# A change to a kernel

A Trainium2 kernel in raw Bass. Each change is traced through the code before it is run; then its result is given, and at the end why.

## The inputs

From the reference program:

~~~python
kernel_name = 'mk_hybrid_d1_jaxref_r8_8fa387'
~~~

The reference program's inputs, by name, type and shape:

~~~text
L0_attn_a_x: float32 [32, 256, 128]
L0_attn_a_Wq: float32 [128, 128]
L0_attn_a_bq: float32 [128]
L0_attn_a_Wk: float32 [128, 128]
L0_attn_a_bk: float32 [128]
L0_attn_a_Wv: float32 [128, 128]
L0_attn_a_bv: float32 [128]
L0_attn_a_Wa: float32 [128, 1]
L0_attn_a_ba: float32 [1]
L0_attn_a_Wb: float32 [128, 1]
L0_attn_a_bb: float32 [1]
L0_attn_a_Wg: float32 [128, 128]
L0_attn_a_bg: float32 [128]
L0_attn_a_Wo: float32 [128, 128]
L0_attn_a_bo: float32 [128]
L0_attn_b_W_in: float32 [128, 772]
L0_attn_b_conv_w: float32 [512, 4]
L0_attn_b_conv_b: float32 [512]
L0_attn_b_dt_bias: float32 [4]
L0_attn_b_A_log: float32 [4]
L0_attn_b_D: float32 [4]
L0_attn_b_norm_w: float32 [256]
L0_attn_b_W_out: float32 [256, 128]
L0_ffn_w_gate: int32 [384, 128]
L0_ffn_w_up: int32 [384, 128]
L0_ffn_w_down: int32 [128, 384]
~~~

## The kernel

This version passes the check below. Parts that the changes do not touch are left out, as marked.

~~~python
import concourse.bass as bass
from concourse import mybir
from contextlib import ExitStack
BATCH, SEQ, DIM = 32, 256, 128
HIDDEN = 384
HEADS, HEAD_DIM, STATE = 4, 64, 128
INNER = HEADS * HEAD_DIM
TAPS = 4
CHUNK = 32
PROJ = 2 * INNER + 2 * STATE + HEADS
P = 128
TILES = BATCH * SEQ // P
GROUP_TILES = 4
GROUP = GROUP_TILES * P
STREAMS = 2
PAIRS = TILES // (GROUP_TILES * STREAMS)
PAIR_COLS = STREAMS * GROUP
# ... lines 18 to 20 left out
FF_BLOCKS = HIDDEN // P
# ... lines 22 to 39 left out
def build(nc, x_in, Wq, bq, Wk, bk, Wv, bv, Wa, ba, Wb, bb, Wg, bg, Wo, bo,
          W_in, conv_w, conv_b, dt_bias, A_log, D_skip, norm_w, W_out,
          w_gate, w_up, w_down, tables, out):
    f32, f16, i32 = mybir.dt.float32, mybir.dt.float16, mybir.dt.int32
    ALU, ACT, AX = mybir.AluOpType, mybir.ActivationFunctionType, mybir.AxisListType
    ds = bass.ds
    ctx = ExitStack()
    with ctx:
        def sb(name, shape, dt=f32):
            return ctx.enter_context(nc.sbuf_tensor(name, shape, dt))
        def sem(name):
            return ctx.enter_context(nc.semaphore(name))
        def upto(n, u):
            return STREAMS * n + u + 1
        paced = []
        def pace(name):
            paced.append(sem(name))
            return paced[-1]
        x_all = sb("x_all", [P, TILES * DIM])
# ... lines 59 to 72 left out
        wout_sb = sb("wout_sb", [P, INNER_BLOCKS, DIM])
        wout_raw = sb("wout_raw", [P, INNER_BLOCKS, DIM])
# ... lines 75 to 80 left out
        aexp_row = sb("aexp_row", [P, HEADS])
        aneg_row = sb("aneg_row", [P, HEADS])
        ff_int = sb("ff_int", [P, 3, HIDDEN], i32)
        ff_raw = sb("ff_raw", [P, 3, HIDDEN])
# ... lines 85 to 91 stand in the diff
        stats = [sb(f"stats{u}", [P, GROUP_TILES, 6]) for u in U]
        mv = [sb(f"mv{u}", [P, GROUP_TILES, 2]) for u in U]
# ... lines 94 to 105 stand in the diff
        ARENA = 20 * GROUP + 64
        arena = [sb(f"arena{u}", [P, ARENA]) for u in U]
        def carver():
            at = [0]
            def carve(cols):
                a, at[0] = at[0], at[0] + cols
                assert at[0] <= ARENA, at[0]
                return [arena[u][:, a:a + cols] for u in U]
            return carve
        carve = carver()
        kb, ksq, kn, kT = carve(GROUP), carve(GROUP), carve(GROUP), carve(GROUP)
        vtok, qT, gT, xb = carve(GROUP), carve(GROUP), carve(GROUP), carve(GROUP)
        gam, LT, PT = carve(BATCHES * TRI), carve(BATCHES * TRI), carve(BATCHES * TRI)
        Tm, Rm, WT, og = carve(GROUP), carve(GROUP), carve(GROUP), carve(GROUP)
# ... lines 120 to 123 left out
        xbc = [carve(GROUP) for _ in range(CONV_BLOCKS)]
        siluz = [carve(GROUP) for _ in range(INNER_BLOCKS)]
# ... lines 126 to 129 left out
        yT = [carve(GROUP) for _ in range(INNER_BLOCKS)]
        ysq = [carve(GROUP) for _ in range(INNER_BLOCKS)]
# ... lines 132 to 139 left out
        bank = [[ctx.enter_context(nc.psum_tensor(f"bank{u}_{k}", [P, GROUP], f32)) for k in range(4)]
                for u in U]
        first_x_in, second_x_in, rest_x_in, x_out = (sem(n) for n in ("first_x_in", "second_x_in", "rest_x_in", "x_out"))
        tables_in, attn_in, later_in = sem("tables_in"), sem("attn_in"), sem("later_in")
# ... lines 144 to 151 stand in the diff
                              "w0_mm", "corr_mm", "WT_mm", "PT_mm", "OT_mm", "y_mm"))
        kb_done, v_done, ablog_done, ab_done, q_done, g_done, ksq_done, kss_done, kmax_done, kinv_done, kn_done, kT_done = (
            pace(n) for n in ("kb_done", "v_done", "ablog_done", "ab_done", "q_done", "g_done", "ksq_done", "kss_done",
                              "kmax_done", "kinv_done", "kn_done", "kT_done"))
        gam_done, LTraw_done, LT_done, w0_done, v1_done, WT_done, PT_done, og_done, xb_done = (
            pace(n) for n in ("gam_done", "LTraw_done", "LT_done", "w0_done", "v1_done",
                              "WT_done", "PT_done", "og_done", "xb_done"))
# ... lines 159 to 173 stand in the diff
            sem(n) for n in ("dt_mm", "e_done", "decay_done", "decay1_done", "dAT_mm", "back_mm")]
        ATTN_DMAS = 14
        LATER_DMAS = 8 + CONV_BLOCKS + INNER_BLOCKS + HEADS
        def tile4(ap):
            return ap.rearrange("p (t c) -> p t c", t=GROUP_TILES)
        def cols(k):
            return slice(k * P, (k + 1) * P)
# ... lines 181 to 192 left out
        def nth(n):
            return n + 1
        def taps_upto(i, r, s):
            return TAPS_ALL * i + 2 * (TAPS - 1) * (r // 2) + 2 * (s - 1) + r % 2 + 1
        def x_parts(run, i, u):
            return nth(run * (PAIRS + 1 - u) + i + 1)
        def group_cols(pair, u):
            return ds(pair * PAIR_COLS + u * GROUP, GROUP)
# ... lines 201 to 208 left out
        def _(sp):
            x_tok = x_in.rearrange("b (c p) d -> p (b c) d", p=P)
            x_sb = x_all[:, :].rearrange("p (n d) -> p n d", d=DIM)
            step = GROUP_TILES * STREAMS
            for u in U:
# ... lines 214 to 216 left out
            def load(dst, src, loaded):
                sp.dma_start(dst, src).then_inc(loaded, 16)
# ... lines 219 to 225 left out
            for dst, src in ((bab_row[:, 0:1], ba), (bab_row[:, 1:2], bb), (bk_row[:, :], bk), (bv_row[:, :], bv)):
                load(dst, row(src), attn_in)
# ... lines 228 to 237 left out
            load(ff_int[:, 0, :].rearrange("p (k d) -> p k d", d=DIM), w_gate.rearrange("(k p) d -> p k d", p=P), later_in)
            load(ff_int[:, 1, :].rearrange("p (k d) -> p k d", d=DIM), w_up.rearrange("(k p) d -> p k d", p=P), later_in)
# ... lines 240 to 254 left out
            for k in range(PAIRS):
                for u in U:
                    sp.wait_ge(x_done, upto((PHASES - 1) * PAIRS + k + 1, u))
# ... lines 258 to 261 left out
        def _(pool):
# ... lines 263 to 265 left out
            nc.gpsimd.memset(dstep[:, :], 0.0).then_inc(consts_set, 1)
            pool.wait_ge(consts_set, 4)
            def ln_rstd(k, u):
# ... lines 269 to 274 stand in the diff
                    pool.wait_ge(rest_x_in, 16 * (PAIRS - 2))
                    pool.wait_ge(second_x_in, 16)
                    pool.wait_ge(first_x_in, 16 * STREAMS)
                    pool.wait_ge(xb_done, upto(ib, v))
                    pool.wait_ge(x_done, upto(ib, v))
                    nc.gpsimd.tensor_tensor(tile4(xb[v]), tile4(x_all[:, group_cols(ib, v)]),
                                            bo_row[:, :].unsqueeze(1).broadcast_to([P, GROUP_TILES, P]),
                                            ALU.add).then_inc(xb_done, 1)
                if iu is not None:
                    ln_rstd(iu + 1, u)
                if jf is not None:
# ... lines 286 to 294 left out
            for u in U:
                ln_rstd(0, u)
# ... lines 297 to 299 left out
            with pool.Fori(0, PAIRS - 1) as i:
                attention_half(1, i, 0, i, i + 1)
                attention_half(0, i + 1, 1, i, i + 1)
# ... lines 303 to 320 stand in the diff
                    for h in range(HEADS):
                        pool.wait_ge(hgam_done[u], nth(HEADS * iu + h + 1))
                        pool.wait_ge(cb_done[u], nth(BATCHES * (iu + 1)))
                        pool.wait_ge(hy_mm[u], nth(HEADS * iu + (h - 1 if h >= 2 else 0)))
                        nc.gpsimd.tensor_tensor(score[h % 2][u], cb[u], hgam[h % 2][u], ALU.mult).then_inc(score_done[u], 1)
                    for r in range(INNER_BLOCKS):
                        pool.wait_ge(ydt_done[u], nth(INNER_BLOCKS * iu + r + 1))
                        pool.wait_ge(sz_done[u], nth(INNER_BLOCKS * (iu + 1)))
                        nc.gpsimd.tensor_tensor(yT[r][u], yT[r][u], siluz[r][u], ALU.mult).then_inc(yT_done[u], 1)
                if v is not None:
                    ln_rstd(2 * PAIRS + jf + 1, v)
                if u is not None:
# ... lines 333 to 336 left out
            with pool.Fori(0, PAIRS - 1) as i:
# ... lines 338 to 340 left out
            ffn(1)
        @block.scalar
        def _(act):
# ... lines 344 to 349 stand in the diff
                                     ACT.Copy).then_inc(T_done[u], 1)
            def R_out(u, i, level):
                act.wait_ge(R_mm[u], nth(LEVELS * i + level + 1))
                if level == 0:
                    nc.scalar.activation(Rm[u], bank[u][0][:, :], ACT.Copy).then_inc(R_done[u], 1)
                elif level < LEVELS - 1:
                    nc.scalar.activation(halves(Rm[u], level, 1), halves(bank[u][0][:, :], level, 1),
                                         ACT.Copy).then_inc(R_done[u], 1)
                else:
                    nc.scalar.activation(halves(Rm[u], level, 1), packed(bank[u][0][:, 0:GROUP // 2], level),
                                         ACT.Copy).then_inc(R_done[u], 1)
            def attention_half(u, iu, v, ib, jf):
                inverse, end, begin = iu is not None, ib is not None, jf is not None
                if end:
                    act.wait_ge(w0_mm, upto(ib + 1, v))
                    nc.scalar.activation(w0tok[v], bank[v][3][:, 0:BATCHES * P], ACT.Copy).then_inc(w0_done, 1)
                if inverse:
                    R_out(u, iu, 0)
                if end:
                    act.wait_ge(WT_mm, upto(ib + 1, v))
                    nc.scalar.activation(WT[v], bank[v][1][:, :], ACT.Copy).then_inc(WT_done, 1)
# ... lines 371 to 388 left out
                if begin:
                    act.wait_ge(q_mm, upto(jf + 1, v))
                    act.wait_ge(PT_mm, upto(jf, v))
                    nc.scalar.activation(qT[v], bank[v][3][:, :], ACT.Identity, bias=bq_col[:, :]).then_inc(q_done, 1)
                if inverse:
                    R_out(u, iu, 3)
                if begin:
                    act.wait_ge(kT_mm, upto(jf + 1, v))
                    nc.scalar.activation(kT[v], bank[v][1][:, :], ACT.Copy).then_inc(kT_done, 1)
# ... lines 398 to 403 stand in the diff
                    nc.scalar.activation(gT[v], bank[v][1][:, :], ACT.Sigmoid, bias=bg_col[:, :]).then_inc(g_done, 1)
                if inverse:
# ... lines 406 to 411 stand in the diff
                                 ACT.Copy).then_inc(W_set[0], 1)
            for u in U:
                feature_major(0, u, 3)
# ... lines 415 to 418 left out
            nc.scalar.activation(ff_raw[:, :, :], ff_int[:, :, :], ACT.Copy).then_inc(ff_float, 1)
            with act.Fori(0, PAIRS - 1) as i:
                attention_half(1, i, 0, i, i + 1)
                attention_half(0, i + 1, 1, i, i + 1)
            attention_half(1, PAIRS - 1, 0, PAIRS - 1, None)
# ... lines 424 to 430 stand in the diff
                def high_x(k, i, u):
                    act.wait_ge(xnT_done, upto(k + 1, u))
                    nc.scalar.activation(xh[u][:, :], xnT[u][:, :], ACT.Copy).then_inc(xh_done[u], 1)
                def next_x(u, i):
                    k = (2 * run + 1) * PAIRS + i + 1
                    act.wait_ge(up_mm[u], nth(FF_BLOCKS * (i + 1 + PAIRS * run)))
                    feature_major(k, u, 0)
                    if u == 0 or not (isinstance(i, int) and i == PAIRS - 1):
                        high_x(k, i + 1, u)
                def ffn_half(u, i, prev):
                    n = FF_BLOCKS * (i + PAIRS * run)
                    def gate(j):
                        act.wait_ge(gate_mm[u], nth(n + j + 1))
# ... lines 444 to 461 stand in the diff
                with act.Fori(0, PAIRS - 1) as i:
                    ffn_half(1, i, i)
                    ffn_half(0, i + 1, i)
                ffn_half(1, PAIRS - 1, PAIRS - 1)
# ... lines 466 to 468 left out
            def space_half(u, iu, v, jf):
                end, begin = u is not None, v is not None
                def first_tap(r):
                    act.wait_ge(conv_mm[v], nth(CONV_BLOCKS * jf + r + 1))
                    act.wait_ge(ydt_done[v], nth(INNER_BLOCKS * jf))
                    nc.scalar.activation(xbc[r][v], bank[v][(0, 3, 1, 0)[r]][:, :], ACT.Identity,
                                         scale=convw_sb[:, r, TAPS - 1:TAPS],
                                         bias=convb_sb[:, r:r + 1]).then_inc(conv_init[v], 1)
# ... lines 477 to 479 left out
                def silu_z(r):
                    act.wait_ge(z_mm[v], nth(INNER_BLOCKS * jf + r + 1))
# ... lines 482 to 494 left out
                if begin and v == 0:
                    act.wait_ge(back_mm, nth(jf + 1))
                    act.wait_ge(habc_mm[0], nth(HEADS * jf))
                    act.wait_ge(decay1_done, nth(jf))
                    nc.scalar.activation(decay[:, :], bank[0][2][:, 0:ROWS], ACT.Exp).then_inc(decay_done, 1)
                elif begin:
                    act.wait_ge(decay_done, nth(jf + 1))
                    act.wait_ge(habc_mm[v], nth(HEADS * jf))
                    nc.scalar.activation(decay1[:, :], decay[:, DT:2 * DT], ACT.Copy).then_inc(decay1_done, 1)
# ... lines 504 to 508 left out
                    silu_x(1)
                    first_tap(3)
                    silu_z(0)
                if end:
# ... lines 513 to 518 stand in the diff
                    for b in range(BATCHES):
                        act.wait_ge(cb_mm[v], nth(BATCHES * jf + b + 1))
                        act.wait_ge(score_done[v], nth(HEADS * jf))
                        nc.scalar.activation(cb[v][:, b * TRI:(b + 1) * TRI], bank[v][1 + b][:, 0:TRI],
                                             ACT.Copy).then_inc(cb_done[v], 1)
            space_half(None, None, 0, 0)
            space_half(0, 0, 1, 0)
            with act.Fori(0, PAIRS - 1) as i:
# ... lines 527 to 531 left out
        def _(dve):
            def stats_of(k, u, pair, behind=1):
                if not isinstance(k, int) or k >= PAIRS:
                    dve.wait_ge(x_done, upto(k - behind, u))
                for t in range(GROUP_TILES):
                    last = nc.vector.bn_stats(stats[u][:, t, :], x_all[:, ds(pair * PAIR_COLS + u * GROUP + t * P, P)])
                last.then_inc(stats_done, 1)
                dve.wait_ge(stats_done, upto(k + 1, u))
                nc.vector.memset(carrier[u][:, :], 0.0)
# ... lines 541 to 559 stand in the diff
            dve.wait_ge(consts_set, 4)
            dve.wait_ge(attn_in, 16 * ATTN_DMAS)
            def per_tile(ap):
                return ap.unsqueeze(1).broadcast_to([P, GROUP_TILES, ap.shape[-1]])
            def masked(u, i, level):
                dve.wait_ge(Z_mm[u], nth(LEVELS * i + level + 1))
                dve.wait_ge(R_mm[u], nth(LEVELS * i))
                if level == 0:
                    nc.vector.tensor_tensor(tile4(Tm[u]), tile4(bank[u][1][:, :]), per_tile(masks[0]),
                                            ALU.mult).then_inc(W_done[u], 1)
                else:
                    n = 2 ** level
                    nc.vector.tensor_tensor(
                        halves(Wlev[level][u], level, 0).rearrange("p (t q) n -> p t q n", t=GROUP_TILES),
                        bank[u][1][:, 0:GROUP // 2].rearrange("p (t q n) -> p t q n", t=GROUP_TILES, n=n),
                        halves(masks[level], level, 0).unsqueeze(1).broadcast_to([P, GROUP_TILES, P // (2 * n), n]),
                        ALU.mult).then_inc(W_done[u], 1)
            def gated(dst, u, banks):
                for b in range(BATCHES):
                    for c in range(2):
                        last = nc.vector.scalar_tensor_tensor(
                            dst[u][:, strip(b, c)], bank[u][banks[b]][:, c * SEQ:c * SEQ + SEQ - c * P],
                            tile4(ab[u])[:, 2 * b + c, 1:2], gam[u][:, strip(b, c)], ALU.mult, ALU.mult)
                return last
            def attention_half(u, iu, v, ib, jf):
                inverse, end, begin = iu is not None, ib is not None, jf is not None
                if inverse:
                    masked(u, iu, 0)
                if end:
                    dve.wait_ge(corr_mm, upto(ib + 1, v))
                    second = tile4(vtok[v])[:, 1:GROUP_TILES:2, :]
                    nc.vector.tensor_tensor(second, second,
                                            bank[v][2][:, 0:BATCHES * P].rearrange("p (b c) -> p b c", c=P),
                                            ALU.subtract).then_inc(v1_done, 1)
                if inverse:
                    masked(u, iu, 1)
                    nxt = (iu + 1) % PAIRS
                    stats_of(iu + 1, u, nxt)
# ... lines 598 to 602 left out
                if begin:
                    dve.wait_ge(ab_mm, upto(jf + 1, v))
                    nc.vector.tensor_tensor(tile4(ablog[v]), tile4(bank[v][2][:, 0:2 * GROUP_TILES]),
                                            per_tile(bab_row[:, :]), ALU.add).then_inc(ablog_done, 1)
                    dve.wait_ge(k_mm, upto(jf + 1, v))
                    nc.vector.tensor_tensor(tile4(kb[v]), tile4(bank[v][0][:, :]), per_tile(bk_row[:, :]),
# ... lines 609 to 614 stand in the diff
                    nc.vector.tensor_tensor(tile4(vtok[v]), tile4(bank[v][1][:, :]), per_tile(bv_row[:, :]),
                                            ALU.add).then_inc(v_done, 1)
                    dve.wait_ge(ksq_done, upto(jf + 1, v))
                    nc.vector.tensor_reduce(kss[v], tile4(ksq[v]), AX.X, ALU.add).then_inc(kss_done, 1)
                    dve.wait_ge(kss_done, upto(jf + 1, v))
                    nc.vector.tensor_scalar(kss[v], kss[v], 1e-24, None, ALU.max).then_inc(kmax_done, 1)
                if end:
                    dve.wait_ge(OT_mm, upto(ib + 1, v))
                    dve.wait_ge(y_mm, upto(ib, v))
                    nc.vector.tensor_tensor(og[v], bank[v][2][:, :], gT[v], ALU.mult).then_inc(og_done, 1)
                if begin:
                    dve.wait_ge(kinv_done, upto(jf + 1, v))
                    dve.wait_ge(OT_mm, upto(jf, v))
                    nc.vector.tensor_tensor(tile4(kn[v]), tile4(kb[v]),
                                            kinv[v].unsqueeze(2).broadcast_to([P, GROUP_TILES, P]),
                                            ALU.mult).then_inc(kn_done, 1)
                if inverse:
                    masked(u, iu, 4)
                if begin:
                    dve.wait_ge(abc_mm, upto(jf + 1, v))
                    for b in range(BATCHES):
                        for c in range(2):
                            last = nc.vector.tensor_tensor_scan(
                                gam[v][:, strip(b, c)], bank[v][0][:, b * SEQ + c * P:(b + 1) * SEQ],
# ... lines 639 to 645 stand in the diff
                    dve.wait_ge(G_mm, upto(jf + 1, v))
                    dve.wait_ge(corr_mm, upto(jf, v))
                    gated(LT, v, (2, 3)).then_inc(LTraw_done, 1)
                if inverse:
                    masked(u, iu, 6)
                if end:
                    dve.wait_ge(y_mm, upto(ib + 1, v))
                    dve.wait_ge(xb_done, upto(ib + 1, v))
                    nc.vector.tensor_tensor(x_all[:, group_cols(ib, v)], bank[v][0][:, :], xb[v],
                                            ALU.add).then_inc(x_done, 1)
# ... lines 656 to 661 left out
            with dve.Fori(0, PAIRS - 1) as i:
# ... lines 663 to 669 left out
            nc.vector.scalar_tensor_tensor(widest[:, :], wmin[:, :], -1.0, wmax[:, :], ALU.mult, ALU.max).then_inc(widest_step, 1)
# ... lines 671 to 676 left out
            def ffn(run):
                phase = 2 * run + 1
                def low_x(i, u):
                    dve.wait_ge(xh_done[u], x_parts(run, i, u))
                    nc.vector.tensor_tensor(xl[u][:, :], xnT[u][:, :], xh[u][:, :], ALU.subtract).then_inc(xl_done[u], 1)
                def add_residual(u, i):
                    dve.wait_ge(down_mm, upto(i + PAIRS * run + 1, u))
                    nc.vector.scalar_tensor_tensor(x_all[:, group_cols(i, u)], bank[u][3][:, :], DEQUANT,
                                                   x_all[:, group_cols(i, u)], ALU.mult, ALU.add).then_inc(x_done, 1)
                def ffn_half(u, i, prev):
                    nxt = (i + 1) % PAIRS
                    k = phase * PAIRS + i + 1
                    n = FF_BLOCKS * (i + PAIRS * run)
                    def hidden(j):
                        dve.wait_ge(silu_done[u], nth(n + j + 1))
                        dve.wait_ge(up_mm[u], nth(n + j + 1))
                        dve.wait_ge(down_mm, upto(i + PAIRS * run, u))
# ... lines 694 to 714 stand in the diff
                    ffn_half(0, i + 1, i)
                ffn_half(1, PAIRS - 1, PAIRS - 1)
                add_residual(1, PAIRS - 1)
            ffn(0)
            dve.wait_ge(later_in, 16 * LATER_DMAS)
            for k in range(INNER_BLOCKS):
                nc.vector.tensor_scalar(wout_sb[:, k, :], wout_raw[:, k, :], normw_col[:, k:k + 1], None,
                                        ALU.mult).then_inc(prep_done, 1)
            dve.wait_ge(aexp_done, 1)
            nc.vector.tensor_scalar(aneg_row[:, :], aexp_row[:, :], -1.0, None, ALU.mult).then_inc(prep_done, 1)
            def add_residual(w, it):
                dve.wait_ge(out_mm, upto(it + 1, w))
                dve.wait_ge(rms_done, upto(it + 1, w))
                for t in range(GROUP_TILES):
                    xs = x_all[:, ds(it * PAIR_COLS + w * GROUP + t * P, P)]
                    last = nc.vector.scalar_tensor_tensor(xs, bank[w][1][:, cols(t)], rms[w][:, t:t + 1], xs,
                                                          ALU.mult, ALU.add)
                last.then_inc(x_done, 1)
            def space_half(u, iu, v, jf, ended):
                end, begin, pair_dt = u is not None, v is not None, v == 0
# ... lines 735 to 740 left out
                def taps(s, *blocks):
                    for q in blocks:
                        if s == 1:
                            dve.wait_ge(conv_init[v], nth(CONV_BLOCKS * jf + q + 1))
# ... lines 745 to 748 left out
                        nc.vector.scalar_tensor_tensor(acc, src, convw_sb[:, q, TAPS - 1 - s:TAPS - s], acc,
                                                       ALU.mult, ALU.add).then_inc(tap_done[v], 1)
                def head_decay(h):
                    dve.wait_ge(habc_mm[u], nth(HEADS * iu + h + 1))
                    dve.wait_ge(score_done[u], nth(HEADS * iu + (h - 1 if h >= 2 else 0)))
                    for b in range(BATCHES):
                        for c in range(2):
                            last = nc.vector.tensor_tensor_scan(
                                hgam[h % 2][u][:, strip(b, c)], bank[u][(3, 0)[h % 2]][:, b * SEQ + c * P:(b + 1) * SEQ],
                                eye_zero[:, 0:SEQ - c * P], 0.0, ALU.mult, ALU.add)
                    last.then_inc(hgam_done[u], 1)
                def skip(r):
                    dve.wait_ge(hy_mm[u], nth(HEADS * iu + 2 * r + 2))
# ... lines 762 to 764 left out
                    nc.vector.scalar_tensor_tensor(yT[r][u], xbc[r][u], skip_col[:, r:r + 1], bank[u][1 + r][:, :],
                                                   ALU.mult, ALU.add).then_inc(ydt_done[u], 1)
                def times_dt(r):
                    dve.wait_ge(xtok_mm[v], nth(INNER_BLOCKS * jf + r + 1))
                    dve.wait_ge(hy_mm[v], nth(HEADS * jf))
# ... lines 770 to 772 left out
                    nc.vector.tensor_tensor(
                        xt[v].rearrange(by_head, t=GROUP_TILES, h=HEADS)[:, :, 2 * r:2 * r + 2, :],
                        bank[v][(2, 3)[r]][:, :].rearrange(by_head, t=GROUP_TILES, h=2),
                        dt.unsqueeze(3).broadcast_to([P, GROUP_TILES, 2, HEAD_DIM]), ALU.mult).then_inc(xt_done[v], 1)
# ... lines 777 to 806 left out
                if pair_dt:
                    for c in SERIES:
                        prior()
                        step(nc.vector.scalar_tensor_tensor(acc_dt[:, :], acc_dt[:, :], c, w2_dt[:, :], ALU.add, ALU.mult))
                    prior()
                    step(nc.vector.scalar_tensor_tensor(acc_dt[:, :], acc_dt[:, :], 1.0, w_dt[:, :], ALU.add, ALU.mult))
                    step(nc.vector.tensor_scalar(relu_dt[:, :], z_dt[:, :], 0.0, None, ALU.max))
                    prior()
                    step(nc.vector.scalar_tensor_tensor(dt_dt[:, :], acc_dt[:, :], 2.0, relu_dt[:, :], ALU.mult, ALU.add))
                    prior()
                    step(nc.vector.tensor_tensor(
                        dA_dt[:, :].rearrange("p (t h) -> p t h", h=HEADS), dt_dt[:, :].rearrange("p (t h) -> p t h", h=HEADS),
                        aneg_row[:, :].unsqueeze(1).broadcast_to([P, STREAMS * GROUP_TILES, HEADS]), ALU.mult))
# ... lines 820 to 824 left out
                if pair_dt:
                    dve.wait_ge(dAT_mm, nth(jf + 1))
                    step(nc.vector.tensor_tensor_scan(csum[:, :], keep[0:ROWS, :], bank[0][2][0:ROWS, 0:P], 0.0,
                                                      ALU.mult, ALU.add))
# ... lines 829 to 832 left out
                    step(nc.vector.tensor_tensor(step_of_chunk[:, :, 1:CHUNK], of_chunk[:, :, 1:CHUNK],
                                                 of_chunk[:, :, 0:CHUNK - 1], ALU.subtract))
# ... lines 835 to 842 left out
                if end:
                    skip(1)
                if begin:
# ... lines 846 to 855 stand in the diff
                    dve.wait_ge(rms_done, upto(iu, u))
                    nc.vector.tensor_scalar(ms[u], bank[u][2][:, 0:GROUP_TILES], 1.0 / INNER, RMS_EPS,
                                            ALU.mult, ALU.add).then_inc(ms_done, 1)
# ... lines 859 to 862 left out
            with dve.Fori(0, PAIRS - 1) as i:
# ... lines 864 to 866 left out
            add_residual(1, PAIRS - 1)
            ffn(1)
        @block.tensor
        def _(pe):
            mm = nc.tensor.matmul
            def transposes(k, u, dst):
                pe.wait_ge(xn_done, upto(k + 1, u))
                for t in range(GROUP_TILES):
                    last = nc.tensor.transpose(bank[u][dst][:, cols(t)], xn[u][:, cols(t)], ident)
                last.then_inc(tr_done, 1)
            for s in paced:
                pe.sem_inc(s, STREAMS)
            for s in (*per_pair, *(s for pair in per_stream for s in pair)):
                pe.sem_inc(s, 1)
            pe.wait_ge(tables_in, 16)
            for u in U:
                transposes(0, u, 3)
            pe.wait_ge(attn_in, 16 * ATTN_DMAS)
            def Z_of(u, i, level):
# ... lines 886 to 888 left out
                elif level == 1:
                    pe.wait_ge(W_done[u], nth(LEVELS * i + 1))
                else:
                    pe.wait_ge(T_done[u], nth((LEVELS - 2) * i + level - 1))
                for t in range(GROUP_TILES):
                    if level == 0:
                        last = nc.tensor.transpose(bank[u][1][:, cols(t)], LT[u][:, diag(t)], ident)
                    else:
                        last = mm(packed(bank[u][1][:, half_cols(t)], level), LT[u][:, diag(t)],
                                  halves(Tm[u][:, cols(t)], level, 0), start=True, stop=True)
                last.then_inc(Z_mm[u], 1)
            def T_of(u, i, level):
                pe.wait_ge(W_done[u], nth(LEVELS * i + level + 1))
                pe.wait_ge(R_done[u], nth(LEVELS * i + level))
# ... lines 903 to 905 left out
                last.then_inc(T_mm[u], 1)
            def R_of(u, i, level):
                if level == 0:
                    pe.wait_ge(W_done[u], nth(LEVELS * i + 1))
                    pe.wait_ge(x_done, upto(i, u))
                elif level < LEVELS - 1:
                    pe.wait_ge(T_done[u], nth((LEVELS - 2) * i + level))
                else:
                    pe.wait_ge(W_done[u], nth(LEVELS * (i + 1)))
                    pe.wait_ge(R_done[u], nth(LEVELS * i + level))
# ... lines 916 to 921 left out
                last.then_inc(R_mm[u], 1)
            def attention_half(u, iu, v, ib, jf):
# ... lines 924 to 926 left out
                if end:
                    pe.wait_ge(R_done[v], nth(LEVELS * (ib + 1)))
# ... lines 929 to 962 left out
                if begin:
                    pe.wait_ge(xnT_done, upto(jf + 1, v))
# ... lines 965 to 978 left out
                if end:
# ... lines 980 to 982 left out
                    else:
                        pe.wait_ge(xnT_done, upto(ib + 2, v))
# ... lines 985 to 992 left out
                if begin:
                    mm(bank[v][3][:, :], wq_sb[:, :], xnT[v][:, :], start=True, stop=True).then_inc(q_mm, 1)
# ... lines 995 to 1011 left out
                if begin:
# ... lines 1013 to 1015 left out
                    for b in range(BATCHES):
                        for c in range(2):
                            last = mm(bank[v][2 + b][:, c * SEQ:c * SEQ + SEQ - c * P], kT[v][:, cols(2 * b + c)],
# ... lines 1019 to 1023 left out
                if begin:
                    mm(bank[v][1][:, :], wg_sb[:, :], xnT[v][:, :], start=True, stop=True).then_inc(g_mm, 1)
# ... lines 1026 to 1030 left out
                if end:
# ... lines 1032 to 1034 left out
                    for t in range(GROUP_TILES):
                        last = mm(bank[v][0][:, cols(t)], og[v][:, cols(t)], wo_sb[:, :], start=True, stop=True)
# ... lines 1037 to 1043 left out
            with pe.Fori(0, PAIRS - 1) as i:
# ... lines 1045 to 1048 left out
            for n in range(3):
                for k in range(FF_BLOCKS):
                    last = nc.tensor.transpose(bank[0][1 + n][:, cols(k)], ff_raw[:, n, cols(k)], ident)
                last.then_inc(ffT_mm, 1)
            pe.wait_ge(widest_step, 3)
            pe.wait_ge(x_done, upto(PAIRS, 0))
            nc.tensor.transpose(bank[0][0][:, 0:P], widest[:, 0:1].broadcast_to([P, P]), ident).then_inc(widest_mm, 1)
# ... lines 1056 to 1062 stand in the diff
                        if exact16:
# ... lines 1064 to 1096 stand in the diff
                with pe.Fori(0, PAIRS - 1) as i:
                    ffn_half(1, i, i)
                    ffn_half(0, i + 1, i)
                ffn_half(1, PAIRS - 1, PAIRS - 1)
                down(1, PAIRS - 1)
            def ffn(run):
                for u in U:
                    pe.wait_ge(x_done, upto((2 * run + 1) * PAIRS, u))
                fits = pe.value_load(narrow[0:1, 0:1], min_val=0, max_val=1)
                with pe.If(fits > 0):
                    ffn_of(run, True)
# ... lines 1108 to 1114 stand in the diff
            for u in U:
                pe.wait_ge(x_done, upto(2 * PAIRS, u))
            pe.wait_ge(prep_done, INNER_BLOCKS + 1)
            def space_half(u, iu, v, jf):
                end, begin, pair_dt = u is not None, v is not None, v == 0
                def conv(r):
                    mm(bank[v][(0, 3, 1, 0)[r]][:, :], win_sb[:, INNER + r * P:INNER + (r + 1) * P], xnT[v][:, :],
                       start=True, stop=True).then_inc(conv_mm[v], 1)
                def gate(r):
                    pe.wait_ge(tap_done[v], nth(taps_upto(jf, 1 + r, TAPS - 1)))
                    mm(bank[v][(3, 1)[r]][:, :], win_sb[:, cols(r)], xnT[v][:, :], start=True, stop=True).then_inc(z_mm[v], 1)
                def token_major(r):
# ... lines 1127 to 1129 left out
                    elif v == 0:
# ... lines 1131 to 1135 left out
                    last.then_inc(xtok_mm[v], 1)
                def spread_decay(w, it, h):
                    if w == 0:
                        pe.wait_ge(decay_done, nth(it + 1))
                    else:
                        pe.wait_ge(decay1_done, nth(it + 1))
                    if h == 0:
                        pe.wait_ge(xt_done[w], nth(INNER_BLOCKS * (it + 1)))
                    elif h == 1:
                        pe.wait_ge(xnT_done, upto(2 * PAIRS + it + 2, w))
                    else:
                        pe.wait_ge(hgam_done[w], nth(HEADS * it + h - 1))
# ... lines 1148 to 1152 left out
                    last.then_inc(habc_mm[w], 1)
                def head_output(h):
# ... lines 1155 to 1165 left out
                    last.then_inc(hy_mm[u], 1)
                if pair_dt:
                    pe.wait_ge(ms_done, upto(jf, 0))
                    for w in U:
                        pe.wait_ge(xnT_done, upto(2 * PAIRS + jf + 1, w))
# ... lines 1171 to 1177 left out
                if begin:
                    pe.wait_ge(xnT_done, upto(2 * PAIRS + jf + 1, v))
# ... lines 1180 to 1185 left out
                if begin:
                    pe.wait_ge(x_done, upto(2 * PAIRS + jf, v))
# ... lines 1188 to 1217 left out
                if begin:
# ... lines 1219 to 1222 left out
                    for b in range(BATCHES):
# ... lines 1224 to 1231 left out
                        last.then_inc(cb_mm[v], 1)
# ... lines 1233 to 1261 left out
~~~

## The check

Each version is built for the chip and then run in the instruction-level simulator with its race detector on. The run must end, and the outputs must be finite and agree with the reference within bounds. A version can fail by a data race, a semaphore race, a deadlock, NaN or inf, wrong values, a read of memory that it has not written, or a refusal by the build. The simulator fills memory that was never written with NaN and refuses most reads of bytes that still belong to an earlier tile.

## Change 1, to the kernel above

~~~diff
--- before.py
+++ after.py
@@ -85,7 +85,6 @@
         gateT, upT = sb("gateT", [P, HIDDEN]), sb("upT", [P, HIDDEN])
         downT = sb("downT", [P, FF_BLOCKS, DIM])
         gate16, up16 = sb("gate16", [P, HIDDEN], f16), sb("up16", [P, HIDDEN], f16)
-        down16 = sb("down16", [P, FF_BLOCKS, DIM], f16)
         wmax, wmin, widest, widest_all = (sb(n, [P, 1]) for n in ("wmax", "wmin", "widest", "widest_all"))
         narrow = sb("narrow", [P, 1], i32)
         U = range(STREAMS)
@@ -94,12 +93,12 @@
         carrier = [sb(f"carrier{u}", [P, 1]) for u in U]
         var_eps = [sb(f"var_eps{u}", [P, GROUP_TILES]) for u in U]
         rstd = [sb(f"rstd{u}", [P, GROUP_TILES]) for u in U]
+        shift = [sb(f"shift{u}", [P, GROUP_TILES]) for u in U]
         xn = [sb(f"xn{u}", [P, GROUP]) for u in U]
         xnT = [sb(f"xnT{u}", [P, GROUP]) for u in U]
         ff = [sb(f"ff{u}", [P, 2 * FF_BLOCKS, GROUP]) for u in U]
         silu_g = [ff[u][:, 0:FF_BLOCKS, :] for u in U]
         xh, xl = ([sb(f"{n}{u}", [P, GROUP], f16) for u in U] for n in ("xh", "xl"))
-        hh, hl = ([sb(f"{n}{u}", [P, FF_BLOCKS, GROUP], f16) for u in U] for n in ("hh", "hl"))
         hidT = [ff[u][:, FF_BLOCKS:, :] for u in U]
         assert LEVELS - 1 == 2 * FF_BLOCKS
         Wlev = [None] + [[ff[u][:, k, :] for u in U] for k in range(LEVELS - 1)]
@@ -144,8 +143,9 @@
         widest_step, widest_mm, narrow_set = sem("widest_step"), sem("widest_mm"), sem("narrow_set")
         consts_set, ff_float, ffT_mm, ffT_done, aexp_done, prep_done = (
             sem("consts_set"), sem("ff_float"), sem("ffT_mm"), sem("ffT_done"), sem("aexp_done"), sem("prep_done"))
-        stats_done, mv_done, var_done, rstd_done, xn_done, tr_done, xnT_done, x_done = (
-            pace(n) for n in ("stats_done", "mv_done", "var_done", "rstd_done", "xn_done", "tr_done", "xnT_done", "x_done"))
+        stats_done, mv_done, var_done, rstd_done, shift_done, xn_done, tr_done, xnT_done, x_done = (
+            pace(n) for n in ("stats_done", "mv_done", "var_done", "rstd_done", "shift_done", "xn_done", "tr_done",
+                              "xnT_done", "x_done"))
         down_mm = pace("down_mm")
         k_mm, v_mm, ab_mm, q_mm, g_mm, kT_mm, abc_mm, G_mm, w0_mm, corr_mm, WT_mm, PT_mm, OT_mm, y_mm = (
             pace(n) for n in ("k_mm", "v_mm", "ab_mm", "q_mm", "g_mm", "kT_mm", "abc_mm", "G_mm",
@@ -159,15 +159,15 @@
         ms_mm, out_mm, ms_done, rms_done = (pace(n) for n in ("ms_mm", "out_mm", "ms_done", "rms_done"))
         Z_mm, T_mm, R_mm, W_done, T_done, R_done = ([sem(f"{n}{u}") for u in U] for n in
                                                     ("Z_mm", "T_mm", "R_mm", "W_done", "T_done", "R_done"))
-        xh_done, xl_done, gate_mm, up_mm, silu_done, hid_done, hh_done, hl_done = ([sem(f"{n}{u}") for u in U] for n in (
-            "xh_done", "xl_done", "gate_mm", "up_mm", "silu_done", "hid_done", "hh_done", "hl_done"))
+        xh_done, xl_done, gate_mm, up_mm, silu_done, hid_done = ([sem(f"{n}{u}") for u in U] for n in (
+            "xh_done", "xl_done", "gate_mm", "up_mm", "silu_done", "hid_done"))
         conv_mm, z_mm, xtok_mm, cb_mm, habc_mm, hy_mm = ([sem(f"{n}{u}") for u in U] for n in (
             "conv_mm", "z_mm", "xtok_mm", "cb_mm", "habc_mm", "hy_mm"))
         conv_init, tap_done, xbc_done, sz_done, xt_done, cb_done = ([sem(f"{n}{u}") for u in U] for n in (
             "conv_init", "tap_done", "xbc_done", "sz_done", "xt_done", "cb_done"))
         hgam_done, score_done, ydt_done, yT_done, ysq_done = ([sem(f"{n}{u}") for u in U] for n in (
             "hgam_done", "score_done", "ydt_done", "yT_done", "ysq_done"))
-        per_stream = (xh_done, xl_done, gate_mm, up_mm, silu_done, hid_done, hh_done, hl_done, Z_mm, T_mm, R_mm, W_done, T_done, R_done, conv_mm, z_mm, xtok_mm, cb_mm, habc_mm, hy_mm, conv_init,
+        per_stream = (xh_done, xl_done, gate_mm, up_mm, silu_done, hid_done, Z_mm, T_mm, R_mm, W_done, T_done, R_done, conv_mm, z_mm, xtok_mm, cb_mm, habc_mm, hy_mm, conv_init,
                       tap_done, xbc_done, sz_done, xt_done, cb_done, hgam_done, score_done, ydt_done, yT_done, ysq_done)
         W_set, dt_step = [sem(f"W_set{u}") for u in U], sem("dt_step")
         per_pair = dt_mm, e_done, decay_done, decay1_done, dAT_mm, back_mm = [
@@ -269,6 +269,7 @@
                 pool.wait_ge(mv_done, upto(k + 1, u))
                 nc.gpsimd.tensor_tensor(var_eps[u][:, :], mv[u][:, :, 1], eps_cols[:, :], ALU.add).then_inc(var_done, 1)
                 pool.wait_ge(var_done, upto(k + 1, u))
+                pool.wait_ge(xn_done, upto(k, u))
                 nc.gpsimd.tensor_tensor(rstd[u][:, :], var_eps[u][:, :], half_neg[:, :], ALU.pow).then_inc(rstd_done, 1)
             def attention_half(u, iu, v, ib, jf):
                 if ib is not None:
@@ -303,18 +304,9 @@
             attention_half(1, PAIRS - 1, 0, PAIRS - 1, None)
             attention_half(None, None, 1, PAIRS - 1, None)
             def ffn(run):
-                def ffn_half(u, i, prev):
-                    n = FF_BLOCKS * (i + PAIRS * run)
-                    ln_rstd((2 * run + 1) * PAIRS + i + 1, u)
-                    for j in range(FF_BLOCKS):
-                        pool.wait_ge(hh_done[u], nth(n + j + 1))
-                        nc.gpsimd.tensor_tensor(hl[u][:, j, :], hidT[u][:, j, :], hh[u][:, j, :],
-                                                ALU.subtract).then_inc(hl_done[u], 1)
-                ffn_half(0, 0, None)
-                with pool.Fori(0, PAIRS - 1) as i:
-                    ffn_half(1, i, i)
-                    ffn_half(0, i + 1, i)
-                ffn_half(1, PAIRS - 1, PAIRS - 1)
+                for i in range(PAIRS):
+                    for u in U:
+                        ln_rstd((2 * run + 1) * PAIRS + i + 1, u)
             ffn(0)
             def space_half(u, iu, v, jf):
                 if u is not None:
@@ -344,6 +336,13 @@
             def feature_major(k, u, src):
                 act.wait_ge(tr_done, upto(k + 1, u))
                 nc.scalar.activation(xnT[u][:, :], bank[u][src][:, :], ACT.Copy).then_inc(xnT_done, 1)
+            def normalise(k, u, pair):
+                act.wait_ge(shift_done, upto(k + 1, u))
+                act.wait_ge(tr_done, upto(k, u))
+                for t in range(GROUP_TILES):
+                    last = nc.scalar.activation(xn[u][:, cols(t)], x_all[:, ds(pair * PAIR_COLS + u * GROUP + t * P, P)],
+                                                ACT.Identity, scale=rstd[u][:, t:t + 1], bias=shift[u][:, t:t + 1])
+                last.then_inc(xn_done, 1)
             def T_out(u, i, level):
                 act.wait_ge(T_mm[u], nth((LEVELS - 2) * i + level))
                 nc.scalar.activation(halves(Tm[u], level, 0), packed(bank[u][2][:, 0:GROUP // 2], level),
@@ -398,6 +397,7 @@
                 if inverse:
                     T_out(u, iu, 4)
                     R_out(u, iu, 4)
+                    normalise(iu + 1, u, (iu + 1) % PAIRS)
                 if begin:
                     act.wait_ge(g_mm, upto(jf + 1, v))
                     act.wait_ge(og_done, upto(jf, v))
@@ -406,6 +406,8 @@
                     T_out(u, iu, 5)
                     R_out(u, iu, 5)
                     R_out(u, iu, 6)
+            for u in U:
+                normalise(0, u, 0)
             act.wait_ge(tables_in, 16)
             nc.scalar.activation(ff[0][:, :, :].rearrange("p k (t c) -> p (k t) c", c=P),
                                  ident.unsqueeze(1).broadcast_to([P, 2 * FF_BLOCKS * GROUP_TILES, P]),
@@ -424,7 +426,7 @@
             for n, dst in enumerate((gateT[:, :], upT[:, :], downT[:, :, :].rearrange("p k d -> p (k d)"))):
                 act.wait_ge(ffT_mm, n + 1)
                 nc.scalar.activation(dst, bank[0][1 + n][:, 0:HIDDEN], ACT.Copy).then_inc(ffT_done, 1)
-            for n, dst in enumerate((gate16[:, :], up16[:, :], down16[:, :, :].rearrange("p k d -> p (k d)"))):
+            for n, dst in enumerate((gate16[:, :], up16[:, :])):
                 nc.scalar.activation(dst, bank[0][1 + n][:, 0:HIDDEN], ACT.Copy).then_inc(ffT_done, 1)
             attention_half(None, None, 1, PAIRS - 1, None)
             def ffn(run):
@@ -444,18 +446,12 @@
                         act.wait_ge(hid_done[u], nth(n))
                         nc.scalar.activation(silu_g[u][:, j, :], bank[u][(1, 3, 1)[j]][:, :], ACT.Silu,
                                              scale=DEQUANT).then_inc(silu_done[u], 1)
-                    def high_part(j):
-                        act.wait_ge(hid_done[u], nth(n + j + 1))
-                        act.wait_ge(down_mm, upto(i + PAIRS * run, u))
-                        nc.scalar.activation(hh[u][:, j, :], hidT[u][:, j, :], ACT.Copy).then_inc(hh_done[u], 1)
                     gate(0)
-                    gate(1)
                     if prev is not None:
                         next_x(1 - u, prev)
-                    high_part(0)
+                    gate(1)
+                    normalise((2 * run + 1) * PAIRS + i + 1, u, (i + 1) % PAIRS)
                     gate(2)
-                    high_part(1)
-                    high_part(2)
                 for u in U:
                     high_x((2 * run + 1) * PAIRS, 0, u)
                 ffn_half(0, 0, None)
@@ -513,6 +509,7 @@
                     square_y(1)
                 if begin:
                     silu_x(2)
+                    normalise(2 * PAIRS + jf + 1, v, (jf + 1) % PAIRS)
                     silu_x(3)
                     silu_z(1)
                     feature_major(2 * PAIRS + jf + 1, v, 0)
@@ -541,19 +538,15 @@
                 for t in range(GROUP_TILES):
                     last = nc.vector.bn_aggr(mv[u][:, t, :], stats[u][:, t, :])
                 last.then_inc(mv_done, 1)
-            def normalise(k, u, pair):
+            def shift_of(k, u):
                 dve.wait_ge(rstd_done, upto(k + 1, u))
-                dve.wait_ge(tr_done, upto(k, u))
-                for t in range(GROUP_TILES):
-                    last = nc.vector.tensor_scalar(xn[u][:, cols(t)],
-                                                   x_all[:, ds(pair * PAIR_COLS + u * GROUP + t * P, P)],
-                                                   mv[u][:, t, 0:1], rstd[u][:, t:t + 1], ALU.subtract, ALU.mult)
-                last.then_inc(xn_done, 1)
+                nc.vector.scalar_tensor_tensor(shift[u][:, :], mv[u][:, :, 0], -1.0, rstd[u][:, :],
+                                               ALU.mult, ALU.mult).then_inc(shift_done, 1)
             dve.wait_ge(first_x_in, 16 * STREAMS)
             for u in U:
                 stats_of(0, u, 0)
             for u in U:
-                normalise(0, u, 0)
+                shift_of(0, u)
             dve.wait_ge(tables_in, 16)
             nc.vector.tensor_copy(ff[1][:, :, :].rearrange("p k (t c) -> p (k t) c", c=P),
                                   ident.unsqueeze(1).broadcast_to([P, 2 * FF_BLOCKS * GROUP_TILES, P])).then_inc(W_set[1], 1)
@@ -609,6 +602,7 @@
                                             ALU.add).then_inc(kb_done, 1)
                 if inverse:
                     masked(u, iu, 3)
+                    shift_of(iu + 1, u)
                 if begin:
                     dve.wait_ge(v_mm, upto(jf + 1, v))
                     dve.wait_ge(WT_mm, upto(jf, v))
@@ -639,7 +633,6 @@
                                 eye_zero[:, 0:SEQ - c * P], 0.0, ALU.mult, ALU.add)
                     last.then_inc(gam_done, 1)
                 if inverse:
-                    normalise(iu + 1, u, nxt)
                     masked(u, iu, 5)
                 if begin:
                     dve.wait_ge(gam_done, upto(jf + 1, v))
@@ -694,21 +687,25 @@
                         nc.vector.scalar_tensor_tensor(hidT[u][:, j, :], bank[u][(2, 0, 2)[j]][:, :], DEQUANT,
                                                        silu_g[u][:, j, :], ALU.mult, ALU.mult).then_inc(hid_done[u], 1)
                     hidden(0)
-                    hidden(1)
-                    normalise(k, u, nxt)
                     if u == 0:
                         low_x(i, 1)
-                    else:
+                    elif not (isinstance(i, int) and i == PAIRS - 1):
                         low_x(i + 1, 0)
-                    hidden(2)
-                    if prev is not None:
-                        add_residual(1 - u, prev)
+                    hidden(1)
                     if u == 0:
                         stats_of(k, 1, nxt, PAIRS - 1)
                     elif not (isinstance(i, int) and i == PAIRS - 1):
                         stats_of(k + 1, 0, (i + 2) % PAIRS, PAIRS - 1)
+                    if prev is not None:
+                        add_residual(1 - u, prev)
+                    if u == 0:
+                        shift_of(k, 1)
+                    elif not (isinstance(i, int) and i == PAIRS - 1):
+                        shift_of(k + 1, 0)
+                    hidden(2)
+                low_x(0, 0)
                 stats_of(phase * PAIRS + 1, 0, 1, PAIRS - 1)
-                low_x(0, 0)
+                shift_of(phase * PAIRS + 1, 0)
                 ffn_half(0, 0, None)
                 with dve.Fori(0, PAIRS - 1) as i:
                     ffn_half(1, i, i)
@@ -846,10 +843,10 @@
                     nxt = (jf + 1) % PAIRS
                     stats_of(2 * PAIRS + jf + 1, v, nxt)
                     taps(1, 2, 3)
+                    shift_of(2 * PAIRS + jf + 1, v)
                     taps(2, 2, 3)
                     times_dt(0)
                     times_dt(1)
-                    normalise(2 * PAIRS + jf + 1, v, nxt)
                     taps(3, 2)
                 if end:
                     dve.wait_ge(ms_mm, upto(iu + 1, u))
@@ -1056,7 +1053,7 @@
             attention_half(None, None, 1, PAIRS - 1, None)
             def ffn_of(run, exact16):
                 phase = 2 * run + 1
-                def gate_up(u, i):
+                def gate_up(u, i, j):
                     it = phase * PAIRS + i
                     n = FF_BLOCKS * (i + PAIRS * run)
                     def project(to, wide, narrow16, j):
@@ -1064,33 +1061,30 @@
                             mm(to, narrow16[:, cols(j)], xh[u][:, :], start=True, stop=False)
                             return mm(to, narrow16[:, cols(j)], xl[u][:, :], start=False, stop=True)
                         return mm(to, wide[:, cols(j)], xnT[u][:, :], start=True, stop=True)
-                    pe.wait_ge(xl_done[u], x_parts(run, i, u))
-                    for j in range(FF_BLOCKS):
-                        if j == 0:
-                            pe.wait_ge(silu_done[u], nth(n))
-                            pe.wait_ge(hid_done[u], nth(n))
-                        elif j == 1:
-                            pe.wait_ge(x_done, upto(it, u))
-                        else:
-                            pe.wait_ge(silu_done[u], nth(n + 1))
-                            pe.wait_ge(hid_done[u], nth(n + 1))
-                        project(bank[u][(1, 3, 1)[j]][:, :], gateT, gate16, j).then_inc(gate_mm[u], 1)
-                        project(bank[u][(2, 0, 2)[j]][:, :], upT, up16, j).then_inc(up_mm[u], 1)
+                    if j == 0:
+                        pe.wait_ge(xl_done[u], x_parts(run, i, u))
+                        pe.wait_ge(silu_done[u], nth(n))
+                        pe.wait_ge(hid_done[u], nth(n))
+                    elif j == 1:
+                        pe.wait_ge(x_done, upto(it, u))
+                    else:
+                        pe.wait_ge(silu_done[u], nth(n + 1))
+                        pe.wait_ge(hid_done[u], nth(n + 1))
+                    project(bank[u][(1, 3, 1)[j]][:, :], gateT, gate16, j).then_inc(gate_mm[u], 1)
+                    project(bank[u][(2, 0, 2)[j]][:, :], upT, up16, j).then_inc(up_mm[u], 1)
                 def down(u, i):
-                    pe.wait_ge(hl_done[u], nth(FF_BLOCKS * (i + PAIRS * run + 1)))
+                    pe.wait_ge(hid_done[u], nth(FF_BLOCKS * (i + PAIRS * run + 1)))
                     for t in range(GROUP_TILES):
                         to = bank[u][3][:, cols(t)]
                         for j in range(FF_BLOCKS):
-                            if exact16:
-                                mm(to, hh[u][:, j, cols(t)], down16[:, j, :], start=(j == 0), stop=False)
-                                last = mm(to, hl[u][:, j, cols(t)], down16[:, j, :], start=False, stop=(j == FF_BLOCKS - 1))
-                            else:
-                                last = mm(to, hidT[u][:, j, cols(t)], downT[:, j, :], start=(j == 0), stop=(j == FF_BLOCKS - 1))
+                            last = mm(to, hidT[u][:, j, cols(t)], downT[:, j, :], start=(j == 0), stop=(j == FF_BLOCKS - 1))
                     last.then_inc(down_mm, 1)
                 def ffn_half(u, i, prev):
-                    gate_up(u, i)
+                    gate_up(u, i, 0)
+                    gate_up(u, i, 1)
                     if prev is not None:
                         down(1 - u, prev)
+                    gate_up(u, i, 2)
                     pe.wait_ge(hid_done[u], nth(FF_BLOCKS * (i + PAIRS * run) + 2))
                     transposes(phase * PAIRS + i + 1, u, 0)
                 ffn_half(0, 0, None)
@@ -1108,7 +1102,7 @@
                 with pe.Else():
                     ffn_of(run, False)
             pe.wait_ge(narrow_set, 1)
-            pe.wait_ge(ffT_done, 6)
+            pe.wait_ge(ffT_done, 5)
             pe.wait_ge(consts_set, 4)
             pe.wait_ge(later_in, 16 * LATER_DMAS)
             ffn(0)
~~~

### Trace

1. The diff, in its order.
 - Buffers: `down16`, `hh` and `hl` go; `shift[u]` [P, 4] arrives.
 - Semaphores: `shift_done` joins the paced ones; `hh_done` and `hl_done` go, also from `per_stream`.
 - Pool: `ln_rstd` gains a wait on `xn_done`; its `ffn` becomes a plain loop of `ln_rstd`.
 - Scalar: new `normalise` (writes `xn[u]` from `x_all`, `rstd`, `shift`), called in the prologue, attention, FFN and space halves; the FP16 down copy and `high_part` go; gate order is altered.
 - Vector: `normalise` becomes `shift_of`; in `ffn_half` the calls are reordered, and `low_x(i + 1, 0)` and `shift_of(k + 1, 0)` become conditional.
 - Tensor: `gate_up` is split by `j`; `down` reads `hidT`/`downT` and waits on `hid_done`; `ffT_done` is awaited at 5.

2. Constants: TILES = 32*256/128 = 64, PAIRS = 64/8 = 8, FF_BLOCKS = 3. Paced semaphores start at 2 through `pe.sem_inc(s, STREAMS)`, and `upto(n, u)` = 2n+u+1; per-stream ones start at 1, and `nth(n)` = n+1. So `upto(k+1, u)` means item (k, u) is done.

3. Removed names. Do any printed lines still use `down16`, `hh` or `hl`? The three consumers (`high_part`, Pool's subtraction, the exact16 branch of `down`) are all removed. `downT` is written by the scalar engine's `enumerate((gateT, upT, downT...))` with `ffT_done`. That loop gives 3 increments, the next now 2: total 5, matching `pe.wait_ge(ffT_done, 5)`. SBUF use shrinks.

4. `shift[u]`: who writes before the read? `shift_of(k, u)` increments `shift_done`, and scalar `normalise` opens with `act.wait_ge(shift_done, upto(k + 1, u))`. Could a later `shift_of` overwrite while scalar still reads? It waits for `rstd_done` of the same k, and Pool issues that only after `pool.wait_ge(xn_done, upto(k, u))`, meaning normalise (k-1, u) has finished. `rstd[u]` is protected by the same wait, which replaces the order the Vector engine formerly gave by reading it itself. `mv[u]` is read by `shift_of` on the engine that rewrites it, ahead of the next `bn_stats`, and `stats_of` waits on that `bn_stats`'s `stats_done` before its `bn_aggr`, which covers the earlier read.

5. `xn[u]` write against the earlier transposes: `act.wait_ge(tr_done, upto(k, u))` covers (k-1, u). The `x_all` bytes: before producing the shift, the Vector engine waited on `first_x_in`, `second_x_in` or `rest_x_in` for the loaded bytes and, from k = PAIRS on, on `x_done` inside `stats_of`, so scalar inherits it. At k = phase*8+8 the pair is 0 and `stats_of` waits `upto(phase*8+1, u)`, the residual add of pair 0. The later residual add waits on matmuls that follow the transposes. Closed. The ACTIVATE form with [P,1] scale and bias pointers is one the Trainium skill's ScalarE page allows.

6. Paced order of `stats_done` and `shift_done` in FFN: before the halves (phase*8+1, 0); half (0,0) gives (+1, 1); half (1,0) gives (+2, 0); half (1,6) gives (+8, 0); half (0,7) gives (+8, 1); half (1,7) is skipped. Strict alternation holds in both, and the skip there is right.

7. FFN run 0, first trips. Tensor: `gate_up(0,0,0)` needs `xl_done[0] >= x_parts(0,0,0)` = nth(1) = 2. Vector did `low_x(0, 0)`: 1+1 = 2. Blocks 0 and 1 issue; block 2 waits for silu and hid of block 0; transposes wait for hid block 1 and `xn_done`. Scalar: gate(0), gate(1), normalise, gate(2). Vector: hidden(0), low_x(0,1), hidden(1), stats, shift, hidden(2). No cycle here.

8. Middle trip, half (1, i) with `prev` = i: scalar's `next_x(0, i)` waits all of `up_mm[0]`, then `tr_done`, both from the previous tensor half. Vector's `add_residual(0, i)` waits `down(0, i)`, issued after block 1 of this half and before block 2; Vector sits after hidden(1), whose inputs come earlier. hidden(0) waits `down_mm` of (i-1, u), issued one half earlier. `bank[u][3]` written by `down` was read by Silu block 1, covered by `hid_done`. No cycle.

9. The conditional `low_x`. Does its count still agree with `x_parts(run, i, u)` = `nth(run * (PAIRS + 1 - u) + i + 1)`? That formula presumes 9 parts per run for stream 0 and 8 for stream 1.
 - Scalar `high_x` for u = 0: one at the start, then one in each `next_x(0, i)` for i = 0..7, as the unchanged line reads `if u == 0 or not (...)`. Total 9.
 - Vector `low_x` for u = 0, old code: one `low_x(0, 0)`, then `else: low_x(i + 1, 0)` in `ffn_half(1, i)` for i = 0..7. Total 9.
 - New code: `elif not (isinstance(i, int) and i == PAIRS - 1): low_x(i + 1, 0)`. Inside `Fori` i takes 0..6, giving 7; the final `ffn_half(1, PAIRS - 1, PAIRS - 1)` has the integer 7 and is skipped. Total 8.
 - Stream 1: `low_x(i, 1)` for i = 0..7, 8 in both.

10. Does run 0 notice? Its last stream-0 wait is `x_parts(0, 7, 0)` = nth(8) = 9, and `xl_done[0]` ends at 1+8 = 9. Run 0 passes.

11. Run 1, stream 0. Vector's first `low_x(0, 0)` waits `xh_done[0] >= x_parts(1,0,0)` = nth(10) = 11; `xh_done[0]` is 1+9 = 10 after run 0 and 11 after run 1's first `high_x`, so it proceeds and brings `xl_done[0]` to 9+1 = 10. Tensor's `gate_up(0, 0, 0)` executes `pe.wait_ge(xl_done[u], x_parts(run, i, u))`, needing 11. The value is 10.

12. Can another increment arrive? `low_x` is the only printed producer of `xl_done`. The next stream-0 call, `low_x(1, 0)`, lies in Vector's `ffn_half(1, 0)`, behind `hidden(0)` of half (0, 0), which waits `silu_done[0]` and `up_mm[0]`. Both need the projection that Tensor has not issued. Scalar waits in `gate(0)` for `gate_mm[0]`. The wait precedes the exact16 test, so both branches have it. The cycle is closed.

13. Forecast: every handover of `shift`, `rstd`, `xn` and `x_all` examined is ordered, and the printed lines show no earlier failure. The second FFN run stops on every schedule, with Tensor waiting for 11 on `xl_done[0]` while it stays at 10. A deadlock is expected.

Verdict before the run: it deadlocks (chance of passing: 3 in 100).

### Result

The version deadlocked.

~~~text
DeadlockException: Deadlock detected!
simulate(): machine quiescent with 6 timeline(s) still parked — deadlock:
  Core 0: DVE waits for ACT, ACT waits for PE, PE waits for DVE.
  The program has branches, so an instruction said to be still to come may never run.
  Core 0: DVE is stuck at I-3055 (EventSemaphore, just before kernel.py:687): silu_done0 (Sem185) is 25 and must be >= 26. ACT I-1488 (Activation, kernel.py:447) would add 1, but comes 1 instruction after I-1487, where ACT is stuck; 5 more instructions would add to it.
  Core 0: ACT is stuck at I-1487 (EventSemaphore, just before kernel.py:447): gate_mm0 (Sem181) is 25 and must be >= 26. PE I-5148 (Matmult, kernel.py:1062) would add 1, but comes 2 instructions after I-5146, where PE is stuck; 11 more instructions would add to it.
  Core 0: PE is stuck at I-5146 (EventSemaphore, just before kernel.py:1061): xl_done0 (Sem179) is 10 and must be >= 11. DVE I-3102 (TensorTensor, kernel.py:674) would add 1, but comes 24 instructions after I-3055, where DVE is stuck.
  Core 0: PL is stuck at I-537 (TensorTensor, kernel.py:270): mv_done (Sem117) is 53 and must be >= 54. DVE I-3073 (BNStatsAggregate, kernel.py:539) would add 1, but comes 13 instructions after I-3055, where DVE is stuck; 2 more instructions would add to it.
  Core 0: SP is stuck at I-95 (EventSemaphore, just before kernel.py:258): x_done (Sem124) is 50 and must be >= 51. DVE I-3173 (TensorScalarPtr, kernel.py:677) would add 1, but comes 45 instructions after I-3055, where DVE is stuck; 3 more instructions would add to it.
~~~

## Trying a fix

Steps 9 to 12 found it: PE's `xl_done0` is 10 and must be >= 11, because `low_x(i + 1, 0)` is skipped at the last half. The ninth part per run must return. Restoring that branch also matches the ninth `high_x` and `x_parts`; the other skips are right.

~~~diff
--- before.py
+++ after.py
@@ -690,5 +690,5 @@
                     if u == 0:
                         low_x(i, 1)
-                    elif not (isinstance(i, int) and i == PAIRS - 1):
+                    else:
                         low_x(i + 1, 0)
                     hidden(1)
~~~

The last half of run 0 now brings `xl_done[0]` to 10, and run 1's first `low_x(0, 0)` to 11, which Tensor awaits. The restored call waits for `xh_done[0]` at 10, supplied by `next_x(0, 7)` after `gate(0)`, whose inputs do not need Vector's later work. The next write of `xnT[0]` follows a later `shift_of` on Vector, so it is ordered. The remaining risk is a fault in run 1 or the tail that the deadlock hid. Chance of passing: 90 in 100.

The patched version passed the check.

The run confirms that the restored call removes the deadlock, and that both FFN runs and the tail behind it pass the check; the patched version was not run on a chip. The patch cures the fault and gives up only the skip of the last stream-0 `low_x`. Dropping the ninth `high_x` and changing `x_parts` to 8 parts per run for stream 0 is another place to mend, untested.

## Why change 1 failed

The rule that decides the case comes from the code's semaphore arithmetic: a wait's target must not exceed the count that the increments able to run ahead of it can bring. Before the change, the unconditional `else:` kept Vector's calls of `low_x` equal to the 9 per run that `x_parts` assumes for stream 0. A chip would hang too, since that arithmetic does not depend on the simulator.

The trace in hindsight. The forecast was right, and steps 9 to 12 decided it. Step 4's remark on `mv[u]` rests on the order of the printed Vector calls together with `stats_of`'s wait on `stats_done`: Pool's new wait on `xn_done` guards `rstd` and `shift`, not `mv`. The patched version keeps those lines and passed. Step 5 leaned partly on left-out attention lines.

To carry over. When a change adds, removes or makes conditional a counted increment, recount the total against every wait whose target depends on it, also those of a later run, here through `x_parts`.
